# A change to a kernel

A Trainium2 kernel in raw Bass. Each change is traced through the code before it is run; then its result is given, and at the end why.

## The inputs

From the reference program:

~~~python
kernel_name = 'mk_gnn_ffn_d1_gnn_r8_e6a30b'
~~~

The reference program's inputs, by name, type and shape:

~~~text
x: float32 [6250, 256]
src: int32 [200000]
dst: int32 [200000]
L0_gnn_W: float32 [256, 256]
L0_gnn_b: float32 [256]
L0_ffn_W_gat: float32 [256, 16]
L0_ffn_att_src: float32 [4, 4]
L0_ffn_att_dst: float32 [4, 4]
L0_ffn_b_gat: float32 [16]
L0_ffn_ln_gamma: float32 [16]
L0_ffn_ln_beta: float32 [16]
L0_ffn_W1: float32 [4, 256, 512]
L0_ffn_b1: float32 [4, 512]
L0_ffn_W2: float32 [4, 512, 256]
L0_ffn_b2: float32 [4, 256]
L0_ffn_edge_index: int32 [2, 131072]
~~~

## The kernel

This version passes the check below. Parts that the changes do not touch are left out, as marked.

~~~python
import concourse.bass as bass
from concourse import mybir
from concourse.alu_op_type import AluOpType as ALU
from contextlib import ExitStack
F32 = mybir.dt.float32
BF16 = mybir.dt.bfloat16
I32 = mybir.dt.int32
ACT = mybir.ActivationFunctionType
AX = mybir.AxisListType
P = 128
KEY_BIAS = 0x10000000
FIELD = 0x1FFF
LOW_BITS = 7
EPS = 1e-5
NEG = -3.0e38
def sort_plan(width, by_column):
    steps, cur = [], 0
    levels = LOW_BITS + (width - 1).bit_length()
    def negated(k, t):
        g = t >> (k - LOW_BITS)
        return g % 2 == 0 and g != (width - 1) >> (k - LOW_BITS)
    def sign_changes(k):
        c = 1 << (k - 1 - LOW_BITS)
        change = [negated(k - 1, t) != negated(k, t) for t in range(width)]
        whole = 0
        while (whole + 1) * 4 * c <= width and change[whole * 4 * c:(whole + 1) * 4 * c] == [False] * c + [True] * 2 * c + [False] * c:
            whole += 1
        runs, t = [], whole * 4 * c
        while t < width:
            end = t
            while end < width and change[end]:
                end += 1
            if end > t:
                runs.append((t, end))
            t = max(end, t + 1)
        return c, whole, runs
    def add(kind, *what):
        nonlocal cur
        steps.append((kind, cur, *what))
        if kind != "flip":
            cur ^= 1
    for k in range(1, LOW_BITS + 1):
        for j in range(k - 1, -1, -1):
            add("low", 1 << j, j == k - 1)
    for k in range(LOW_BITS + 1, levels + 1):
        add("turn", "F")
        add("flip", *sign_changes(k))
        for j in range(k - LOW_BITS - 1, -1, -1):
            add("high", 1 << j)
        add("turn", "T")
        for j in range(LOW_BITS - 1, -1, -1):
            add("low", 1 << j, False)
    if by_column:
        add("turn", "F")
    return steps, cur
FIRST_W, SECOND_W, ROUTE_W = 512, 1088, 1088
PLANS = {"first": sort_plan(FIRST_W, True), "second": sort_plan(SECOND_W, True), "route": sort_plan(ROUTE_W, False)}
WIDTHS = {"first": FIRST_W, "second": SECOND_W, "route": ROUTE_W}
TURNS = {net: [s for s in PLANS[net][0] if s[0] == "turn"] for net in PLANS}
def gnn_ffn_kernel(nc, x, src, dst, gnn_W, gnn_b, W_gat, att_src, att_dst, b_gat, ln_gamma, ln_beta,
                   W1, b1, W2, b2, edge_index, out):
    N, D = x.shape
    E1 = src.shape[0]
    E2 = edge_index.shape[1]
    EXP, _, HID = W1.shape
    HEADS = att_src.shape[0]
    FEAT = HEADS * EXP
    ROW = FEAT + 2 * HEADS
    DX = D + ROW
    WX = DX + ROW
    NX = DX + 6
    KC = D // P
    FC = HID // P
    NB = -(-N // P)
    NBP = NB + 1
    TAIL = N - (NB - 1) * P
    CHUNKS = 2
    RAW_W = (500, 1101)
    MORE = 64
    C_E = (P * RAW_W[0], P * 1024 + MORE * (RAW_W[1] - 1024))
    C_COUNTED = (C_E[0], P * RAW_W[1])
    C_W = (FIRST_W, SECOND_W)
    assert sum(C_E) == E1
    WIN = 2
    G = WIN * P
    RING = 8
    PRING = 3
    ROWS_RING = 16
    RELEASE = 5
    LOADS = 4
    C_WINS = [-(-e // G) for e in C_E]
    C_STEPS = [w + NB - 1 for w in C_WINS]
    WIN_FROM, STEP_FROM = (0, C_WINS[0]), (0, C_STEPS[0])
    WINS, STEPS = sum(C_WINS), sum(C_STEPS)
    halves = lambda n: [(0, n)] if n <= 300 else [(0, n // 2), (n // 2, n)]
    STEP_PARTS = [halves(n) for n in C_STEPS]
    WIN_PARTS = [halves(n) for n in C_WINS]
    LAYS = [[(0, 0), (1, 0)] + [(stage, h) for h in range(len(STEP_PARTS[c])) for stage in (2, 3)]
            + [(4, h) for h in range(len(WIN_PARTS[c]))] for c in range(CHUNKS)]
    LAY_MAX = max(b - a for parts in STEP_PARTS + WIN_PARTS for a, b in parts)
    E2_W = E2 // P
    HQ = 10
    DIGITS_FROM, DIGITS_END = 64, 24
    ROUTE_MARKS = 98
    MARKS = NB
    GG = EXP - 1
    CHT = 4
    NCH = NB // CHT
    REST = NB - NCH * CHT
    GW = -(-(E2 + P * MARKS) // (P * GG * NCH))
    HCOLS = E2_W
    TG = GW * GG * NCH
    BLOCK_WAITS = 9
    NS = FEAT + HEADS
    NC = NS + HEADS + 1
    ctx = ExitStack()
    with ctx:
        dram = lambda n, s, d=F32: nc.dram_tensor(n, s, d, kind="Internal").ap()
        brow_d = dram("brow_d", (3, WX), BF16)
        keys2_d = dram("keys2_d", (P * ROUTE_W,), I32)
        h_d = dram("h_d", (NBP * P, DX))
        xT_d = dram("xT_d", (P, NBP, KC * P))
        tab_d = dram("tab_d", (P * NBP, ROW))
        y_d = dram("y_d", (NB * P, EXP, D))
        sums_d = dram("sums_d", (P * TG, ROW))
        def sb(name, shape, dt=F32):
            return ctx.enter_context(nc.sbuf_tensor(name, shape, dt))
        def sem(name):
            return ctx.enter_context(nc.semaphore(name))
        BLOCKS = {net: -(-WIDTHS[net] // P) for net in WIDTHS}
        T_W = {net: BLOCKS[net] * P for net in WIDTHS}
        SORT_AREA = max(2 * T_W["route"] + 2 * E2_W + FIRST_W * 2 + 2 * RAW_W[1] + C_STEPS[1] + 2 * HCOLS + STEPS, 11460)
        big = sb("big", [P, NBP * NX + SORT_AREA])
        nodes = big[:, 0:NBP * NX]
        nodes3 = nodes.rearrange("p (n c) -> p n c", c=NX)
        node_stats = nodes3[:, :, DX:NX]
        o = NBP * NX
        sortbuf = {net: [big[:, o:o + T_W[net]], big[:, o + T_W["route"]:o + T_W["route"] + T_W[net]]] for net in T_W}
        o += 2 * T_W["route"]
        r_src = big[:, o:o + E2_W].bitcast(I32)
        r_dst = big[:, o + E2_W:o + 2 * E2_W].bitcast(I32)
        o += 2 * E2_W
        key2 = big[:, o - 2 * E2_W:o - 2 * E2_W + TG + 1].bitcast(I32)
        raw_at = o
        edge_rows = big[:, raw_at:raw_at + 2 * FIRST_W + 2 * RAW_W[1]]
        ROWS_AT = (0, 2 * FIRST_W)
        rows_raw, cols_raw = [], []
        for c in range(CHUNKS):
            rows_raw.append(big[:, o:o + RAW_W[c]].bitcast(I32))
            cols_raw.append(big[:, o + (FIRST_W, RAW_W[1])[c]:o + (FIRST_W, RAW_W[1])[c] + RAW_W[c]].bitcast(I32))
            o += 2 * (FIRST_W, RAW_W[1])[c]
        tile_rows = [edge_rows[:, ROWS_AT[c]:ROWS_AT[c] + C_W[c]] for c in range(CHUNKS)]
        tile_cols = [edge_rows[:, ROWS_AT[c] + (FIRST_W, RAW_W[1])[c]:ROWS_AT[c] + (FIRST_W, RAW_W[1])[c] + C_W[c]].bitcast(I32)
                     for c in range(CHUNKS)]
        block_over = big[:, o:o + C_STEPS[1]]
        o += C_STEPS[1]
        dig_hi, dig_lo = big[:, o:o + HCOLS], big[:, o + HCOLS:o + 2 * HCOLS]
        o += 2 * HCOLS
        block_base = big[:, o:o + STEPS]
        o += STEPS
        assert o <= NBP * NX + SORT_AREA
        area = [NBP * NX]
        def over(*shape):
            size = 1
            for d in shape:
                size *= d
            columns = big[:, area[0]:area[0] + size]
            area[0] += size
            if len(shape) == 1:
                return columns
            if len(shape) == 2:
                return columns.rearrange("p (a b) -> p a b", a=shape[0])
            return columns.rearrange("p (a b c) -> p a b c", a=shape[0], b=shape[1])
        edge_ring = over(GG, GW, ROW)
        head_row = over(ROW)
        gat_slot = over(GG, GW).bitcast(I32)
        b_first, b_in, b_reset = over(GW), over(GW), over(GW)
        e_blk = over(GW, HEADS)
        m_run = over(GW + 1, HEADS)
        expo = over(GW, 2 * HEADS)
        keep = over(GW, HEADS)
        carry_dst, carry_sum = over(HEADS), over(NS)
        tails = over(4, NS)
        spill_lo = over(P)
        spill_hi = over(NB, NC)
        carried = over(NB, NC)
        m_carried, m_node = over(NB, HEADS), over(NB, HEADS)
        shares = over(2, NB, HEADS)
        row_vals = over(NC)
        nsum = over(NB, ROW)
        nw = [over(NB * FEAT) for _ in range(3)]
        nv = [over(NB) for _ in range(14)]
        score = [over(NB) for _ in range(EXP)]
        rank = [over(NB) for _ in range(EXP)]
        den = over(NB, HEADS)
        gate = over(EXP, NB)
        assert area[0] <= NBP * NX + SORT_AREA
        gathered = sb("gathered", [P, RING, WIN, DX])
        flat = gathered[:, :, :, :].rearrange("p r t c -> p (r t c)")
        hidden = flat[:, 0:2 * FC * CHT * P].rearrange("p (s f c) -> p s f c", s=2, f=FC)
        mid = sb("mid", [P, RING * WIN * P])
        onehot = mid[:, :].rearrange("p (r t c) -> p r t c", r=RING, t=WIN)
        junk = sb("junk", [P, RAW_W[1]], BF16)
        yst = mid[:, :].rearrange("p (s n c) -> p s n c", s=2, n=CHT)
        step_iota = sb("step_iota", [P, C_STEPS[1]])
        xn = flat[:, 0:4 * D].rearrange("p (u c) -> p u c", u=2)
        xT = flat[:, 4 * D:8 * D].rearrange("p (u c) -> p u c", u=2)
        hst = flat[:, 8 * D:8 * D + 4 * DX].rearrange("p (u t c) -> p u t c", u=2, t=2)
        wraw = flat[:, 8 * D + 4 * DX:10 * D + 4 * DX].rearrange("p (k c) -> p k c", k=KC)
        wt = flat[:, 10 * D + 4 * DX:10 * D + 4 * DX + KC * WX].rearrange("p (k c) -> p k c", k=KC)
        mark_iota = sb("mark_iota", [P, ROUTE_MARKS], I32)
        node_iota = sb("node_iota", [P, 64])
        step_rows = sb("step_rows", [P, ROWS_RING, WIN])
        split_all = sb("split_all", [P, P])
        ident = sb("ident", [P, P])
        iota_c = sb("iota_c", [P, P])
        tri = sb("tri", [P, P])
        ones = sb("ones", [P, P])
        iota_i = sb("iota_i", [P, 1], I32)
        bits = sb("bits", [P, 1], I32)
        sign = sb("sign", [P, 1])
        thr = sb("thr", [P, NBP])
        signsum = sb("signsum", [P, CHUNKS, NBP])
        zero_bf = sb("zero_bf", [P, P], BF16)
        oh_hi = sb("oh_hi", [P, HQ, 64], BF16)
        oh_lo = sb("oh_lo", [P, HQ, P], BF16)
        digit_axis = sb("digit_axis", [P, P])
        late = sb("late", [P, CHT * KC * P + NBP * ROW])
        wait_tab = late[0:1, 0:STEPS].bitcast(I32)
        ring_tab = late[32:33, 0:STEPS].bitcast(I32)
        node_tab = late[64:65, 0:STEPS].bitcast(I32)
        free_tab = late[96:97, 0:WINS].bitcast(I32)
        row_tab = late[0:1, STEPS:2 * STEPS].bitcast(I32)
        window_of = late[:, 2 * STEPS:2 * STEPS + LAY_MAX]
        assert 2 * STEPS + LAY_MAX <= CHT * KC * P + NBP * ROW
        xc = late[:, 0:CHT * KC * P].rearrange("p (n c) -> p n c", n=CHT)
        table = late[:, CHT * KC * P:].rearrange("p (n f) -> p n f", f=ROW)
        small = sb("small", [P, 16])
        small_i = sb("small_i", [P, 5], I32)
        end_idx = sb("end_idx", [P, 64], I32)
        histo = sb("histo", [P, 3, 65])
        last_row = sb("last_row", [P, P])
        edge_idx = sb("edge_idx", [P, TG], I32)
        starts = sb("starts", [P, TG + 1])
        inside = sb("inside", [P, TG + 1])
        stats = sb("stats", [P, NBP, 6])
        mv = sb("mv", [P, NBP, 2])
        std = sb("std", [P, NBP])
        rstd = sb("rstd", [P, NBP])
        brow = mid[0:1, 1216:1216 + 2 * WX].rearrange("p (a c) -> p a c", a=2)
        brow_parts = late[0:1, 0:3 * WX // 2].bitcast(BF16).rearrange("p (a c) -> p a c", a=3)
        bias3 = sb("bias3", [3, WX], BF16)
        ones_bf = sb("ones_bf", [3, P], BF16)
        bcol = sb("bcol", [P, KC])
        wg = sb("wg", [P, KC, ROW])
        att_w = sb("att_w", [P, KC, FEAT])
        att = sb("att", [P, 2, FEAT])
        gpar = sb("gpar", [P, 3, FEAT])
        weights = sb("weights", [P, EXP * (KC * HID + FC * D)])
        w1s = weights[:, 0:EXP * KC * HID].rearrange("p (e k f) -> p e k f", e=EXP, k=KC)
        w2s = weights[:, EXP * KC * HID:].rearrange("p (e k f) -> p e k f", e=EXP, k=FC)
        b1s = sb("b1s", [P, EXP, FC])
        b2s = sb("b2s", [1, EXP, D])
        tails_t = step_iota[0:NS, 0:4 * P].rearrange("p (a c) -> p a c", a=4)
        run_m = sb("run_m", [NS, P + 1])
        run_s = sb("run_s", [NS, P + 1])
        run_e = sb("run_e", [NS, 2, P])
        BANK_NODES = 512 // NC
        SPILL_PARTS = [(a, min(a + BANK_NODES, NB), at) for a, at in zip(range(0, NB, BANK_NODES), (6, 7, 0))]
        head_node = sb("head_node", [P, 2])
        head_i = sb("head_i", [P, 3], I32)
        ps = ctx.enter_context(nc.psum_tensor("ps", [P, 8 * 512], F32))
        bank = lambda b: ps[:, b * 512:(b + 1) * 512]
        h_banks = [ps[:, b * 512:(b + 2) * 512].rearrange("p (t c) -> p t c", t=2) for b in (2, 6)]
        ps_step = [bank(2 + j)[:, 0:DX] for j in range(PRING)]
        ps_hist = bank(6)[:, 0:64]
        ps_iota = bank(5)[:, 0:P]
        ps_tab = [bank(1), bank(7)]
        S = {}
        def s(name):
            if name not in S:
                S[name] = sem(name)
            return S[name]
        raw_in, w_in, w2_in = [s("raw_in0"), s("raw_in1")], s("w_in"), s("w2_in")
        X_PARTS = (0, 16, 32, 50)
# ... lines 286 to 299 left out
        tiles_ready, rows_ready, landed, slot_free = s("tiles_ready"), s("rows_ready"), s("landed"), s("slot_free")
        rows_in = [s(f"rows_in{j}") for j in range(RING)]
        onehot_ready, step_done, step_added = s("onehot_ready"), s("step_done"), s("step_added")
        digits_in, digit_ready, digit_done = s("digits_in"), s("digit_ready"), s("digit_done")
# ... lines 304 to 324 left out
        PAIR = 2 * EXP * D
        fin_slot = ([weights[:, q * PAIR:(q + 1) * PAIR] for q in range(EXP * (KC * HID + FC * D) // PAIR)]
                    + [flat[:, q * PAIR:(q + 1) * PAIR] for q in range(RING * WIN * D // PAIR)])
        fin_slot = [a.rearrange("p (t e c) -> p t e c", t=2, e=EXP) for a in fin_slot]
        FR = len(fin_slot)
        PAIRS = NB // 2
        assert PAIRS % FR == 0 and NB % 2 == 1
        fin_in = [s(f"fin_in{j}") for j in range(FR)]
        UNITS = NBP // 2
        FIRST_STEPS, FIRST_OUT = PLANS["first"]
        F_TURNS = len(TURNS["first"])
        EARLY_SIGNS, LAY_FROM = 36, F_TURNS - len(LAYS[0])
        def units_between(turn):
            level, to_low = divmod(turn, 2)
            if to_low:
                return 1 if level >= 3 else 0
            return 2 if level >= 5 else 1
# ... lines 342 to 346 left out
        STAT_FIRST, STAT_TILES = 16, 4
        stat_tiles = lambda gap: range(min(STAT_FIRST + STAT_TILES * gap, NBP), min(STAT_FIRST + STAT_TILES * (gap + 1), NBP))
        NORM_PARTS = X_PARTS
        VAR_GAP = {-(-(NORM_PARTS[m + 1] - STAT_FIRST) // STAT_TILES): m for m in (1, 2)}
        COST = {"low": 1.37, "high": 1.35, "flip": 0.5, "lay": 1.2, "tiles": 5.0, "keys": 4.0, "save": 0.3, "flags": 9.0}
        def place(entries, first, last):
            total = sum(COST.get(entry[0], 0.7) for _, entry in entries)
            where, at, spent = [], first, 0.0
            for net, entry in entries:
                at = max(at, first + int((last - first - 8) * spent / total))
                if entry[0] == "turn":
                    where.append((at, net, ("begin", *entry[1:])))
# ... lines 359 to 364 left out
                spent += COST.get(entry[0], 0.7)
            assert at <= last
            return where
        second = [("second", ("keys",))] + [("second", st) for st in PLANS["second"][0]]
        for n, lay in enumerate(LAYS[1]):
            second.insert(len(second) - 8 + n, ("second", ("lay", n)))
        second.append(("second", ("tiles",)))
        route = [("route", ("keys",))] + [("route", st) for st in PLANS["route"][0]] + [("route", ("save",)), ("route", ("flags",))]
        SIDE = place(second, RING, C_STEPS[0] - 20)
        SIDE += place(route, SIDE[-1][0] + 2, STEPS - 24)
        DVE_AT, PE_AT, ACT_AT = ([[] for _ in range(STEPS)] for _ in range(3))
        for at, net, entry in SIDE:
            if entry[0] in ("begin", "lay"):
                PE_AT[at - 3].append((net, entry))
            if entry[0] in ("begin", "save"):
                ACT_AT[at + 1].append((net, entry))
            DVE_AT[at].append((net, entry))
        chunk_of = lambda k: int(k >= STEP_FROM[1])
        load_start = lambda k: max(k // LOADS * LOADS, STEP_FROM[chunk_of(k)])
        starts_load = lambda k: load_start(k) == k
        load_count = lambda k: min(k // LOADS * LOADS + LOADS, STEP_FROM[chunk_of(k)] + C_STEPS[chunk_of(k)]) - k
        digit_steps = STEPS - DIGITS_END - DIGITS_FROM
        first_digit = lambda k: min(max(k - DIGITS_FROM, 0), digit_steps) * HCOLS // digit_steps
        digits_of = lambda k: range(first_digit(k), first_digit(k + 1))
        block = ctx.enter_context(nc.Block())
        @block.sync
        def _(sp):
            for c in range(1):
                sp.dma_start(rows_raw[0], src[0:C_E[0]].rearrange("(p t) -> p t", p=P)).then_inc(raw_in[0], 16)
                sp.dma_start(cols_raw[0], dst[0:C_E[0]].rearrange("(p t) -> p t", p=P)).then_inc(raw_in[0], 16)
            def load_x(m):
                a, b = X_PARTS[m], min(X_PARTS[m + 1], NB - 1)
                sp.dma_start(nodes3[:, a:b, 0:D], x[a * P:b * P, :].rearrange("(n p) c -> p n c", p=P)).then_inc(x_in[m], 16)
            load_x(0)
            sp.dma_start(wraw[:, :, :], gnn_W.rearrange("(k p) c -> p k c", p=P)).then_inc(w_in, 16)
            sp.dma_start(brow[:, 0, 0:D], gnn_b.rearrange("(a c) -> a c", a=1)).then_inc(w_in, 16)
            sp.dma_start(bcol[:, :], gnn_b.rearrange("(k p) -> p k", p=P), allow_slow_non_contiguous=True).then_inc(w_in, 16)
            sp.dma_start(wg[:, :, 0:FEAT], W_gat.rearrange("(k p) f -> p k f", p=P)).then_inc(wg_in, 16)
            for q, a in enumerate((att_src, att_dst)):
                sp.dma_start(att[:, q, :], a.rearrange("(o h) e -> o (h e)", o=1).to_broadcast([P, FEAT])).then_inc(wg_in, 16)
            load_x(1)
            sp.wait_ge(consts, 1)
            load_x(2)
            sp.dma_start(nodes3[0:TAIL, NB - 1, 0:D], x[(NB - 1) * P:N, :]).then_inc(x_in[2], 16)
            for raw, edges in ((rows_raw[1], src), (cols_raw[1], dst)):
                split = C_E[0] + P * 1024
                sp.dma_start(raw[:, 0:1024], edges[C_E[0]:split].rearrange("(p t) -> p t", p=P)).then_inc(raw_in[1], 16)
                sp.dma_start(raw[0:MORE, 1024:RAW_W[1]], edges[split:E1].rearrange("(p t) -> p t", p=MORE)).then_inc(raw_in[1], 16)
            e2 = edge_index.rearrange("a (p t) -> a p t", p=P)
            sp.dma_start(r_src, e2[0]).then_inc(raw2_in, 16)
            sp.dma_start(r_dst, e2[1]).then_inc(raw2_in, 16)
            for q, a in enumerate((b_gat, ln_gamma, ln_beta)):
                sp.dma_start(gpar[:, q, :], a.rearrange("(o f) -> o f", o=1).to_broadcast([P, FEAT])).then_inc(w2_in, 16)
            for e in range(EXP):
                sp.dma_start(w1s[:, e, :, :], W1[e].rearrange("(k p) f -> p k f", p=P)).then_inc(w2_in, 16)
                sp.dma_start(w2s[:, e, :, :], W2[e].rearrange("(k p) f -> p k f", p=P)).then_inc(w2_in, 16)
                sp.dma_start(b1s[:, e, :], b1[e].rearrange("(f p) -> p f", p=P), allow_slow_non_contiguous=True).then_inc(w2_in, 16)
            sp.wait_ge(bias_split, 1)
            sp.dma_start(brow_d.rearrange("(o a) c -> o a c", o=1), brow_parts[:, :, :]).then_inc(bias_stored, 16)
            sp.wait_ge(bias_stored, 16)
            sp.dma_start(bias3[:, :], brow_d[:, :]).then_inc(bias_in, 16)
            sp.dma_start(b2s[:, :, :], b2.rearrange("(o e) c -> o e c", o=1)).then_inc(w2_in, 16)
            h_u = h_d.rearrange("(u t p) c -> p u t c", t=2, p=P)
            def store_h(u, par):
                sp.wait_ge(h_copied, u + 1)
                sp.dma_start(h_u[:, bass.ds(u, 1), :, :].rearrange("p o t c -> p (o t) c"),
                             hst[:, par, :, :]).then_inc(h_stored[par], 16)
            with sp.Fori(0, UNITS // 2) as i:
                for par in range(2):
                    store_h(2 * i + par, par)
            store_h(UNITS - 1, 0)
            def note_window(i, j):
                sp.wait_ge(rows_in[j], 32 * i + 32)
                sp.sem_inc(landed, 1)
            def free_window(w):
                steps = sp.value_load(free_tab[0:1, bass.ds(w, 1)], min_val=1, max_val=STEPS)
                sp.wait_ge(step_done, steps)
                sp.sem_inc(slot_free, 1)
            sp.wait_ge(tab_ready, 1)
            for w in range(RING):
                note_window(0, w)
                if w >= RELEASE:
                    free_window(w - RELEASE)
            turn_over = (WIN_FROM[1] + RELEASE) // RING
            with sp.Fori(1, turn_over) as i:
                for j in range(RING):
                    note_window(i, j)
                    free_window(i * RING + j - RELEASE)
            for j in range(RING):
                w = turn_over * RING + j
                note_window(turn_over, j)
                if w - RELEASE == WIN_FROM[1]:
                    sp.wait_ge(tab_ready, 2)
                free_window(w - RELEASE)
            with sp.Fori(turn_over + 1, WINS // RING) as i:
                for j in range(RING):
                    note_window(i, j)
                    free_window(i * RING + j - RELEASE)
            for j in range(WINS % RING):
                note_window(WINS // RING, j)
                free_window(WINS - WINS % RING + j - RELEASE)
            sp.wait_ge(table_ready, 1)
            sp.dma_start(tab_d.rearrange("(p n) f -> p n f", p=P), table[:, :, :]).then_inc(table_stored, 16)
            def store_xT(u, par):
                sp.wait_ge(xT2_ready, u + 1)
                sp.dma_start(xT_d[:, bass.ds(2 * u, 2), :], xT[:, par, :].rearrange("p (t c) -> p t c", t=2)).then_inc(xT_stored[par], 16)
            with sp.Fori(0, UNITS // 2) as i:
                for par in range(2):
                    store_xT(2 * i + par, par)
            store_xT(UNITS - 1, 0)
            for par in range(2):
                sp.wait_ge(xT_stored[par], 16 * (UNITS // 2 + 1 - par))
            def load_chunk(start, tiles):
                sp.dma_start(xc[:, 0:tiles, :], xT_d[:, bass.ds(start, tiles), :]).then_inc(xc_in, 16)
            def expert_outputs(i, start, tiles, next_start, blocks):
                for e in range(EXP):
                    if e == EXP - 1 and next_start is not None:
                        sp.wait_ge(up_done, (i + 1) * EXP * FC)
                        load_chunk(next_start, CHT)
                    sp.wait_ge(y_copied, EXP * i + e + 1)
                    sp.dma_start(y_d[bass.ds(start * P, tiles * P), e, :].rearrange("(n p) c -> p n c", p=P),
                                 yst[:, e % 2, 0:tiles, :]).then_inc(y_stored[e % 2], 16)
                    if blocks and e < GG:
                        k = (i - 1) * GG + e
                        sp.wait_ge(block_summed, k + 1)
                        sp.dma_start(sums_d.rearrange("(p t) f -> p t f", p=P)[:, bass.ds(k * GW, GW), :],
                                     edge_ring[:, e, :, :]).then_inc(block_stored[e], 16)
            load_chunk(NCH * CHT, REST)
            expert_outputs(0, NCH * CHT, REST, 0, False)
            with sp.Fori(1, NCH) as i:
                expert_outputs(i, (i - 1) * CHT, CHT, i * CHT, True)
            expert_outputs(NCH, (NCH - 1) * CHT, CHT, None, True)
            for e in range(2):
                sp.wait_ge(y_stored[e], 16 * (NCH + 1) * EXP // 2)
            def load_final(q, j):
                sp.dma_start(fin_slot[j].rearrange("p t e c -> p t (e c)"),
                             y_d[bass.ds(q * 2 * P, 2 * P), :, :].rearrange("(t p) e c -> p t (e c)", p=P)).then_inc(fin_in[j], 16)
            def store_final(q):
                sp.wait_ge(fin_step, 2 * EXP * (q + 1))
                sp.dma_start(out[bass.ds(q * 2 * P, 2 * P), :].rearrange("(t p) c -> p t c", p=P),
                             nodes[:, bass.ds(q * 2 * NX, 2 * NX)].rearrange("p (t c) -> p t c", t=2)[:, :, 0:D]).then_inc(fin_out, 16)
            for j in range(FR):
                load_final(j, j)
            with sp.Fori(0, PAIRS // FR - 1) as i:
                for j in range(FR):
                    store_final(i * FR + j)
                    load_final((i + 1) * FR + j, j)
            for j in range(FR):
                store_final(PAIRS - FR + j)
                if j == 0:
                    sp.dma_start(fin_slot[0][0:TAIL, 0, :, :], y_d[(NB - 1) * P:N, :, :]).then_inc(fin_in[0], 16)
            sp.wait_ge(fin_step, (2 * PAIRS + 1) * EXP)
            sp.dma_start(out[(NB - 1) * P:N, :], nodes[0:TAIL, (NB - 1) * NX:(NB - 1) * NX + D]).then_inc(fin_out, 16)
            sp.wait_ge(fin_out, 16 * (PAIRS + 1))
        @block.gpsimd
        def _(pool):
            nc.gpsimd.memset(nodes[:, (NB - 1) * NX:NBP * NX], 0.0).then_inc(consts, 1)
            nc.gpsimd.memset(ident[:, :], 0.0).then_inc(consts, 1)
            nc.gpsimd.memset(tri[:, :], 1.0).then_inc(consts, 1)
            pool.wait_ge(consts, 3)
            nc.gpsimd.affine_select(out=ident[:, :], in_=ident[:, :], compare_op=ALU.not_equal, fill=1.0, base=0,
                                    pattern=[[-1, P]], channel_multiplier=1).then_inc(consts, 1)
            nc.gpsimd.affine_select(out=tri[:, :], in_=tri[:, :], compare_op=ALU.is_ge, fill=0.0, base=0,
                                    pattern=[[1, P]], channel_multiplier=-1).then_inc(consts, 1)
            nc.gpsimd.memset(ones[:, :], 1.0).then_inc(consts, 1)
            nc.gpsimd.memset(zero_bf[:, :], 0.0).then_inc(consts, 1)
            nc.gpsimd.iota(iota_i[:, :], [[0, 1]], base=0, channel_multiplier=1).then_inc(consts, 1)
            nc.gpsimd.iota(iota_c[:, :], [[1, P]], base=0, channel_multiplier=0,
                           allow_small_or_imprecise_dtypes=True).then_inc(consts, 1)
            nc.gpsimd.iota(thr[:, :], [[-P, NBP]], base=0, channel_multiplier=0,
                           allow_small_or_imprecise_dtypes=True).then_inc(consts, 1)
            nc.gpsimd.iota(step_iota[:, :], [[1, C_STEPS[1]]], base=0, channel_multiplier=0,
                           allow_small_or_imprecise_dtypes=True).then_inc(consts, 1)
            nc.gpsimd.iota(mark_iota[:, :], [[1, ROUTE_MARKS]], base=0, channel_multiplier=ROUTE_MARKS).then_inc(consts, 1)
            nc.gpsimd.iota(node_iota[:, :], [[P, 64]], base=0, channel_multiplier=1,
                           allow_small_or_imprecise_dtypes=True).then_inc(consts, 1)
            nc.gpsimd.memset(ones_bf[:, :], 1.0).then_inc(consts, 1)
            def normalise(u):
                par = u % 2
                pool.wait_ge(norm1_ready, sum(2 * u >= a for a in NORM_PARTS[:-1]))
                if u >= 2:
                    pool.wait_ge(xn_turned, u - 1)
                for t in range(2):
                    b = 2 * u + t
                    last = nc.gpsimd.tensor_scalar(xn[:, par, t * D:(t + 1) * D], nodes[:, b * NX:b * NX + D],
                                                   mv[:, b, 0:1], rstd[:, b:b + 1], ALU.subtract, ALU.mult)
                last.then_inc(xn_ready, 1)
            pool.wait_ge(wt_copied, 1)
            nc.gpsimd.tensor_copy(brow_parts[:, 0, :], brow[:, 0, :]).then_inc(bias_ready, 1)
            pool.wait_ge(bias_ready, 1)
            nc.gpsimd.tensor_tensor(brow[:, 1, :], brow[:, 0, :], brow_parts[:, 0, :], ALU.subtract).then_inc(bias_ready, 1)
            pool.wait_ge(bias_ready, 2)
            nc.gpsimd.tensor_copy(brow_parts[:, 1, :], brow[:, 1, :]).then_inc(bias_ready, 1)
            pool.wait_ge(bias_ready, 3)
            nc.gpsimd.tensor_tensor(brow[:, 0, :], brow[:, 1, :], brow_parts[:, 1, :], ALU.subtract).then_inc(bias_ready, 1)
            pool.wait_ge(bias_ready, 4)
            nc.gpsimd.tensor_copy(brow_parts[:, 2, :], brow[:, 0, :]).then_inc(bias_split, 1)
            for u in range(UNITS):
                normalise(u)
            for t in range(2):
                pool.wait_ge(h_stored[t], 16 * (UNITS // 2 + 1 - t))
            for c in range(CHUNKS):
                pool.wait_ge(tiles_ready, c + 1)
                for w in range(C_WINS[c]):
                    n = WIN_FROM[c] + w
                    if n >= RING:
                        pool.wait_ge(slot_free, n - RING + 1)
                    for t in range(WIN):
                        at = WIN * w + t
                        nc.gpsimd.indirect_dma_start(
                            gathered[:, n % RING, t, :], None, h_d[:, :],
                            bass.IndirectOffsetOnAxis(ap=tile_cols[c][:, at:at + 1], axis=0)).then_inc(rows_in[n % RING], 16)
            pool.wait_ge(table_stored, 16)
            pool.wait_ge(slot_ready, 1)
            nc.gpsimd.indirect_dma_start(
                head_row, None, tab_d[:, :], bass.IndirectOffsetOnAxis(ap=head_i[:, 0:1], axis=0)).then_inc(head_in, 16)
            def gather_block(i, g, first):
                pool.wait_ge(slot_ready, GG * i + g + 2)
                if not first:
                    pool.wait_ge(block_stored[g], 16 * i)
                pool.sem_inc(gathers_begun, 1)
                for q in range(GW):
                    nc.gpsimd.indirect_dma_start(
                        edge_ring[:, g, q, :], None, tab_d[:, :],
                        bass.IndirectOffsetOnAxis(ap=gat_slot[:, g, q:q + 1], axis=0)).then_inc(gat_in[g], 16)
            for g in range(GG):
                gather_block(0, g, True)
            with pool.Fori(1, NCH) as i:
                for g in range(GG):
                    gather_block(i, g, False)
            for g in range(GG):
                pool.wait_ge(block_stored[g], 16 * NCH)
            pool.wait_ge(ends_ready, 1)
            for n in range(NB):
                nc.gpsimd.indirect_dma_start(
                    nsum[:, n, :], None, sums_d[:, :],
                    bass.IndirectOffsetOnAxis(ap=end_idx[:, n:n + 1], axis=0)).then_inc(node_sums_in, 16)
        @block.scalar
        def _(act):
            turns_done = [0]
            def turn_copies(net, cur, way):
                to = sortbuf[net][1 - cur]
                act.wait_ge(turned, 2 * turns_done[0] + 1)
                turns_done[0] += 1
# ... lines 609 to 619 left out
            def count_signs(q):
                c, b = divmod(q, NBP)
                if q == 0 or q == NBP:
                    act.wait_ge(raw_in[c], 32 * (c + 1))
                    act.wait_ge(consts, 16)
                if q:
                    act.wait_ge(sums_ready, q)
                nc.scalar.activation(junk[:, 0:RAW_W[c]], rows_raw[c], ACT.Sign, bias=thr[:, b:b + 1],
                                     accum_out=signsum[:, c, b:b + 1]).then_inc(sums_ready, 1)
            def deviations(m):
                a, b = NORM_PARTS[m], NORM_PARTS[m + 1]
                act.wait_ge(var1_ready, m + 1)
                nc.scalar.activation(std[:, a:b], mv[:, a:b, 1], ACT.Sqrt).then_inc(std1_ready, 1)
            def copy_xT(u):
                act.wait_ge(xn_turned, u + 1)
                if u >= 2:
                    act.wait_ge(h_done, u - 1)
                nc.scalar.activation(xT[:, u % 2, :], bank(4 + u % 2), ACT.Copy).then_inc(xT_ready, 1)
            def copy_h(u):
                par = u % 2
                act.wait_ge(h_done, u + 1)
                if u >= 2:
                    act.wait_ge(h_stored[par], 8 * (u - par))
                nc.scalar.activation(nodes3[:, 2 * u:2 * u + 2, D:DX], h_banks[par][:, :, DX:WX], ACT.Copy)
                nc.scalar.activation(hst[:, par, :, :], h_banks[par][:, :, 0:DX], ACT.Copy).then_inc(h_copied, 1)
            def unit(u):
                copy_xT(u)
                if u:
                    copy_h(u - 1)
# ... lines 649 to 671 left out
            def reload_keys():
                act.wait_ge(keys2_ready, 1)
                out_keys = sortbuf["route"][PLANS["route"][1]].bitcast(I32)
                act.dma_start(keys2_d[0:P * 1024].rearrange("(b q p) -> q b p", q=P, p=P),
                              out_keys[:, 0:1024].rearrange("q (b p) -> q b p", p=P)).then_inc(keys2_stored, 16)
                act.dma_start(keys2_d[P * 1024:P * ROUTE_W].rearrange("(q p) -> q p", p=P),
                              out_keys[0:ROUTE_W - 1024, 1024:1024 + P]).then_inc(keys2_stored, 16)
                act.wait_ge(keys2_stored, 32)
                halo = bass.AP(tensor=keys2_d.tensor, offset=0, ap=[[TG, P], [1, TG + 1]])
                act.dma_start(key2, halo).then_inc(keys2_in, 16)
            rows_at = [None]
            def rows_of_step(k):
                if k == STEP_FROM[1]:
                    act.wait_ge(tab_ready, 2)
                if k >= ROWS_RING:
                    act.wait_ge(onehot_ready, k - ROWS_RING + 1)
                if starts_load(k):
                    n = load_count(k)
                    rows_at[:] = nc.values_load_multi_w_load_instructions(
                        row_tab[0:1, k:k + n], engines=(mybir.EngineType.Activation,), min_val=0, max_val=ROWS_AT[1] + C_W[1] - WIN,
                        skip_runtime_bounds_check_because="the table holds clamped columns")[1]
                nc.scalar.activation(step_rows[:, k % ROWS_RING, :], edge_rows[:, bass.ds(rows_at[k - load_start(k)], WIN)], ACT.Copy).then_inc(rows_ready, 1)
            def digit(q):
                if q >= HQ:
                    act.wait_ge(digit_done, q + 1 - HQ)
                nc.scalar.activation(oh_hi[:, q % HQ, :], digit_axis[:, 0:64], ACT.Sign, bias=dig_hi[:, q:q + 1])
                nc.scalar.activation(oh_lo[:, q % HQ, :], digit_axis[:, :], ACT.Sign, bias=dig_lo[:, q:q + 1]).then_inc(digit_ready, 1)
            AHEAD = 8
# ... lines 700 to 718 left out
            def copy_xT2(u, par, first):
                act.wait_ge(xn2_turned, u + 1)
                if not first:
                    act.wait_ge(xT_stored[par], 8 * (u - par))
                nc.scalar.activation(xT[:, par, :], bank(4 + par), ACT.Copy).then_inc(xT2_ready, 1)
# ... lines 724 to 757 left out
        def _(pe):
# ... lines 759 to 779 left out
            def turn_x(u, par, ready, turned_x, first, until):
                pe.wait_ge(ready, u + 1)
                if not first:
                    pe.wait_ge(until, u - 1)
                for t in range(2 * KC):
                    last = nc.tensor.transpose(bank(4 + par)[:, t * P:(t + 1) * P], xn[:, par, t * P:(t + 1) * P], ident[:, :])
                last.then_inc(turned_x, 1)
            def multiply_h(u, par, first):
                pe.wait_ge(xT_ready, u + 1)
                if not first:
                    pe.wait_ge(h_copied, u - 1)
                for t in range(2):
                    o = h_banks[par][:, t, 0:WX]
                    for k in range(KC):
                        at = (t * KC + k) * P
                        nc.tensor.matmul(o, xT[:, par, at:at + P], wt[:, k, :], start=(k == 0), stop=False)
                    last = nc.tensor.matmul(o, ones_bf[:, :], bias3[:, :], start=False, stop=True)
                last.then_inc(h_done, 1)
# ... lines 798 to 837 left out
            def unit(u):
                turn_x(u, u % 2, xn_ready, xn_turned, u < 2, xT_ready)
                if u == 1:
                    pe.wait_ge(bias_in, 16)
                if u:
                    multiply_h(u - 1, (u - 1) % 2, u < 3)
# ... lines 844 to 854 left out
            def step(k):
                if k == STEP_FROM[1]:
                    pe.wait_ge(tab_ready, 2)
                windows = pe.value_load(wait_tab[0:1, k:k + 1], min_val=1, max_val=WINS)
                slot = pe.value_load(ring_tab[0:1, k:k + 1], min_val=0, max_val=(RING - 1) * WIN * DX)
                pe.wait_ge(onehot_ready, k + 1)
                if k >= PRING:
                    pe.wait_ge(step_added, k + 1 - PRING)
                pe.wait_ge(landed, windows)
                for t in range(WIN):
                    last = nc.tensor.matmul(ps_step[k % PRING], onehot[:, k % RING, t, :], flat[:, bass.ds(slot + t * DX, DX)],
                                            start=(t == 0), stop=(t == WIN - 1))
                last.then_inc(step_done, 1)
            def digit(q):
                pe.wait_ge(digit_ready, q + 1)
                nc.tensor.matmul(ps_hist, oh_lo[:, q % HQ, :], oh_hi[:, q % HQ, :], start=False, stop=False).then_inc(digit_done, 1)
# ... lines 871 to 889 left out
            def expert_chunk(i, tiles, first):
                T = tiles * P
# ... lines 892 to 925 left out
        def _(dve):
            V = nc.vector
            n = [0]
            def done(ins):
                n[0] += 1
                ins.then_inc(vec, 1)
                dve.wait_ge(vec, n[0])
            turns_done = [0]
            def sort_step(net, which):
# ... lines 935 to 947 left out
                elif kind == "low":
# ... lines 949 to 954 left out
                    V.tensor_tensor(tlo, lo, hi, ALU.min)
                    done(V.tensor_tensor(thi, lo, hi, ALU.max))
                elif kind == "high":
                    d, = what
                    whole = width // (2 * d) * 2 * d
                    last = None
                    if whole:
# ... lines 962 to 964 left out
                        V.tensor_tensor(tlo, lo, hi, ALU.min)
                        last = V.tensor_tensor(thi, lo, hi, ALU.max)
                    pairs_left = max(width - whole - d, 0)
                    if pairs_left:
                        lo, hi = frm[:, whole:whole + pairs_left], frm[:, whole + d:whole + d + pairs_left]
                        V.tensor_tensor(to[:, whole:whole + pairs_left], lo, hi, ALU.min)
                        last = V.tensor_tensor(to[:, whole + d:whole + d + pairs_left], lo, hi, ALU.max)
                    alone = whole + pairs_left, min(whole + d, width)
                    if alone[0] < alone[1]:
                        last = V.tensor_copy(to[:, alone[0]:alone[1]], frm[:, alone[0]:alone[1]])
                    done(last)
            def turn_begin():
                dve.sem_inc(sort_ready, 1)
            def turn_end(net, cur, way):
                to = sortbuf[net][1 - cur]
                turns_done[0] += 1
                dve.wait_ge(turned, 2 * turns_done[0])
                if net == "first":
                    done(V.tensor_copy(to[:, 256:512], bank(1)[:, 0:256]))
                dve.wait_ge(turn_copied, turns_done[0])
            def layer_stats():
                dve.wait_ge(stats_in, C_STEPS[1] + 1)
                for b in range(NBP):
                    last = V.bn_aggr(mv[:, b, :], node_stats[:, b, :])
                done(last)
                done(V.tensor_scalar_add(mv[:, :, 1], mv[:, :, 1], EPS))
                dve.sem_inc(var_ready, 1)
# ... lines 992 to 1017 left out
            def chunk_tiles(c):
                net = ("first", "second")[c]
                at = PLANS[net][1]
                width = C_W[c]
                srt, oth = sortbuf[net][at].bitcast(I32)[:, 0:width], sortbuf[net][1 - at].bitcast(I32)[:, 0:width]
                done(V.tensor_scalar(oth, srt, 13, FIELD, ALU.logical_shift_right, ALU.bitwise_and))
                V.tensor_copy(tile_rows[c], oth)
                done(V.tensor_scalar(srt, srt, FIELD, None, ALU.bitwise_and))
                done(V.tensor_scalar_min(tile_cols[c], srt, N - 1))
                dve.sem_inc(tiles_ready, 1)
            def lay_steps(c, n):
# ... lines 1029 to 1049 left out
                elif stage == 1:
                    done(V.tensor_copy(small[0:NB, 4:5], tab[0:NB, 2:3]))
                    done(V.tensor_scalar(block_over[0:NB, 0:C_STEPS[c]], step_iota[0:NB, 0:C_STEPS[c]], small[0:NB, 4:5], None, ALU.is_ge))
                    dve.sem_inc(steps_ready, 1)
                elif stage == 2:
# ... lines 1055 to 1057 left out
                elif stage == 3:
                    w = window_of[:, 0:b - a]
                    done(V.scalar_tensor_tensor(out=w, in0=step_iota[:, a:b], scalar=1.0, in1=tab[:, 0:b - a], op0=ALU.mult, op1=ALU.subtract))
                    done(V.tensor_scalar(w, w, float(C_WINS[c] - 1), float(WIN_FROM[c]), ALU.min, ALU.add))
                    V.tensor_scalar_add(wait_tab[:, k], w[0:1, :], 1.0)
                    V.tensor_scalar(row_tab[:, k], w[0:1, :], float(WIN), float(ROWS_AT[c] - WIN * WIN_FROM[c]), ALU.mult, ALU.add)
                    done(V.tensor_copy(ring_tab[:, k], w[32:33, :]))
                    done(V.tensor_scalar(ring_tab[:, k], ring_tab[:, k], RING - 1, None, ALU.bitwise_and))
                    done(V.tensor_scalar(ring_tab[:, k], ring_tab[:, k], float(WIN * DX), None, ALU.mult))
                    if half == len(STEP_PARTS[c]) - 1:
                        wins = C_WINS[c]
                        done(V.tensor_scalar(block_over[0:NB, 0:wins], step_iota[0:NB, 0:wins], small[0:NB, 9:10], None, ALU.is_ge))
                    dve.sem_inc(steps_ready, 1)
                else:
                    wins = slice(WIN_FROM[c] + a, WIN_FROM[c] + b)
                    done(V.scalar_tensor_tensor(out=free_tab[:, wins], in0=step_iota[96:97, a:b], scalar=float(STEP_FROM[c] + 1),
                                                in1=tab[96:97, 0:b - a], op0=ALU.add, op1=ALU.add))
                    if b == C_WINS[c]:
                        end = WIN_FROM[c] + b
                        done(V.memset(free_tab[:, end - 1:end], STEP_FROM[c] + C_STEPS[c]))
                    dve.sem_inc(steps_ready, 1)
                    if b == C_WINS[c]:
                        dve.sem_inc(tab_ready, 1)
            def attention_weights():
                dve.wait_ge(wg_in, 48)
                for q in range(2):
                    done(V.tensor_tensor(att_w[:, :, :], wg[:, :, 0:FEAT], att[:, q, :].unsqueeze(1).to_broadcast([P, KC, FEAT]), ALU.mult))
                    last = V.tensor_reduce(wg[:, :, FEAT + q * HEADS:FEAT + (q + 1) * HEADS],
                                           att_w[:, :, :].rearrange("p k (h e) -> p k h e", h=HEADS), axis=AX.X, op=ALU.add)
                    if q == 0:
                        done(last)
                last.then_inc(wg_ready, 1)
            def centre_weights():
                dve.wait_ge(wg_summed, 1)
                V.scalar_tensor_tensor(out=wg[:, :, :], in0=bank(6)[:, 0:ROW].unsqueeze(1).to_broadcast([P, KC, ROW]), scalar=-1.0 / D,
                                       in1=wg[:, :, :], op0=ALU.mult, op1=ALU.add).then_inc(wg_ready, 1)
            def tile_stats(tiles):
                last = None
                for b in tiles:
                    last = V.bn_stats(stats[:, b, :], nodes[:, b * NX:b * NX + D])
                return last
            def variances(m):
                a, b = NORM_PARTS[m], NORM_PARTS[m + 1]
                V.tensor_scalar_add(mv[:, a:b, 1], mv[:, a:b, 1], EPS).then_inc(var1_ready, 1)
            def deviations(m):
                a, b = NORM_PARTS[m], NORM_PARTS[m + 1]
                dve.wait_ge(std1_ready, m + 1)
                V.reciprocal(rstd[:, a:b], std[:, a:b]).then_inc(norm1_ready, 1)
# ... lines 1106 to 1152 left out
            def route_keys():
                f0 = sortbuf["route"][0]
                s0 = f0.bitcast(I32)
                V.memset(s0[:, E2_W:T_W["route"]], KEY_BIAS | 0x63FFDFFF)
                done(V.scalar_tensor_tensor(out=r_src, in0=r_dst, scalar=14, in1=r_src,
                                            op0=ALU.logical_shift_left, op1=ALU.bitwise_or))
                V.tensor_scalar(s0[:, 0:E2_W], r_src, KEY_BIAS | 0x2000, None, ALU.bitwise_or)
                marks = s0[0:MORE, E2_W:E2_W + ROUTE_MARKS]
                done(V.scalar_tensor_tensor(out=marks, in0=mark_iota[0:MORE, :], scalar=14, in1=mark_iota[0:MORE, :],
                                            op0=ALU.logical_shift_left, op1=ALU.bitwise_or))
                done(V.tensor_scalar(marks, marks, KEY_BIAS, None, ALU.bitwise_or))
                done(V.tensor_scalar(f0, f0, sign[:, 0:1], None, ALU.mult))
# ... lines 1165 to 1180 left out
            def spread(k):
                dve.wait_ge(rows_ready, k + 1)
                if k >= RING:
                    dve.wait_ge(step_done, k + 1 - RING)
                V.scalar_tensor_tensor(out=onehot[:, k % RING, :, :], in0=ps_iota.unsqueeze(1).to_broadcast([P, WIN, P]),
                                       scalar=block_base[:, k:k + 1],
                                       in1=step_rows[:, k % ROWS_RING, :].unsqueeze(2).to_broadcast([P, WIN, P]),
                                       op0=ALU.add, op1=ALU.is_equal).then_inc(onehot_ready, 1)
            nodes_at, last_col = [None], [None]
            def block_stats(k):
                dve.wait_ge(step_added, k + 1)
                V.bn_stats(nodes[:, bass.ds(last_col[0] + DX, 6)], nodes[:, bass.ds(last_col[0], D)]).then_inc(stats_in, 1)
# ... lines 1193 to 1206 left out
            def over_features(a):
                return a.unsqueeze(2).to_broadcast([P, NBP, ROW])
# ... lines 1209 to 1257 left out
            def normalise(u, par, first):
                if not first:
                    dve.wait_ge(xn2_turned, u - 1)
                for t in range(2):
                    last = V.tensor_scalar(xn[:, par, t * D:(t + 1) * D], nodes[:, bass.ds((2 * u + t) * NX, D)],
                                           mv[:, bass.ds(2 * u + t, 1), 0:1].rearrange("p a b -> p (a b)"),
                                           rstd[:, bass.ds(2 * u + t, 1)], ALU.subtract, ALU.mult)
                last.then_inc(xn2_ready, 1)
# ... lines 1266 to 1276 left out
            V.tensor_tensor(end_idx[:, :], ends_at, node_iota[:, :], ALU.add).then_inc(ends_ready, 1)
            V.tensor_reduce(small[:, 0:1], starts[:, 0:TG], axis=AX.X, op=ALU.max)
            done(V.tensor_reduce(small[:, 1:2], starts[:, 1:TG + 1], axis=AX.X, op=ALU.max))
            V.tensor_scalar(small[:, 2:3], small[:, 0:1], NEG, None, ALU.mult)
            V.tensor_scalar(small[:, 3:4], small[:, 0:1], -1.0, 1.0, ALU.mult, ALU.add)
# ... lines 1282 to 1292 left out
            def router_block(i, g, more):
                k = i * GG + g
                waits = [0]
                def after(ins):
                    waits[0] += 1
                    ins.then_inc(block_steps, 1)
                    dve.wait_ge(block_steps, k * BLOCK_WAITS + waits[0])
# ... lines 1300 to 1311 left out
                after(V.tensor_tensor(e_blk, e_blk, rows[:, :, FEAT:FEAT + HEADS], ALU.add))
                after(V.scalar_tensor_tensor(out=e_blk, in0=e_blk, scalar=0.2, in1=e_blk, op0=ALU.mult, op1=ALU.max))
                for h in range(HEADS):
                    last = V.tensor_tensor_scan(m_run[:, 1:GW + 1, h], b_reset, e_blk[:, :, h], m_run[:, 0, h:h + 1], ALU.add, ALU.max)
                after(last)
                V.tensor_tensor(expo[:, :, 0:HEADS], e_blk, m_run[:, 1:GW + 1, :], ALU.subtract)
# ... lines 1318 to 1345 left out
            done(V.tensor_copy(tails_t[:, :, :].rearrange("p a c -> p (a c)"), bank(4)[0:NS, :]))
            done(V.tensor_tensor_scan(run_m[:, 1:P + 1], tails_t[:, 2, :], tails_t[:, 1, :], NEG, ALU.add, ALU.max))
            V.tensor_tensor(run_e[:, 0, :], tails_t[:, 1, :], run_m[:, 1:P + 1], ALU.subtract)
            V.tensor_tensor(run_e[:, 1, :], run_m[:, 0:P], run_m[:, 1:P + 1], ALU.subtract).then_inc(run_expo, 1)
# ... lines 1350 to 1370 left out
            over_f = lambda a: a.unsqueeze(2).to_broadcast([P, NB, FEAT])
            done(V.tensor_tensor(m_node, nsum[:, :, NS:ROW], m_carried, ALU.max))
            V.tensor_tensor(shares[:, 0, :, :], nsum[:, :, NS:ROW], m_node, ALU.subtract)
            V.tensor_tensor(shares[:, 1, :, :], m_carried, m_node, ALU.subtract).then_inc(share_expo, 1)
# ... lines 1375 to 1407 left out
            for a in range(EXP):
                for b in range(a + 1, EXP):
                    done(V.tensor_tensor(nv[0], score[a], score[b], ALU.is_ge))
                    V.tensor_tensor(rank[b], rank[b], nv[0], ALU.add)
                    done(V.tensor_tensor(rank[a], rank[a], nv[0], ALU.subtract))
            V.tensor_tensor(nv[0], score[0], score[1], ALU.max)
            done(V.tensor_tensor(nv[1], score[2], score[3], ALU.max))
            done(V.tensor_tensor(nv[0], nv[0], nv[1], ALU.max))
            done(V.scalar_tensor_tensor(out=nv[12], in0=rank[0], scalar=1.0, in1=score[0], op0=ALU.is_equal, op1=ALU.mult))
            for e in range(1, EXP):
# ... lines 1418 to 1428 left out
            def combine(q, j, n_in, rows, tiles):
                dve.wait_ge(fin_in[j], 16 * n_in)
                for e in range(EXP):
                    for t in range(tiles):
                        if e:
                            dve.wait_ge(fin_step, q * 2 * EXP + (e - 1) * tiles + t + 1)
                        x1 = nodes[0:rows, bass.ds((2 * q + t) * NX, D)]
                        V.scalar_tensor_tensor(out=x1, in0=fin_slot[j][0:rows, t, e, :], scalar=gate[0:rows, e, bass.ds(2 * q + t, 1)],
                                               in1=x1, op0=ALU.mult, op1=ALU.add).then_inc(fin_step, 1)
# ... lines 1438 to 1441 left out
_INS = ["x", "src", "dst", "L0_gnn_W", "L0_gnn_b", "L0_ffn_W_gat", "L0_ffn_att_src", "L0_ffn_att_dst", "L0_ffn_b_gat",
        "L0_ffn_ln_gamma", "L0_ffn_ln_beta", "L0_ffn_W1", "L0_ffn_b1", "L0_ffn_W2", "L0_ffn_b2", "L0_ffn_edge_index"]
def kernel(**inputs):
# ... lines 1445 to 1450 left out
    for name in _INS:
        a = _np.ascontiguousarray(inputs[name])
        arrays[f"in_{name}"] = a
        args.append(nc.dram_tensor(f"in_{name}", a.shape, _mybir.dt.from_np(a.dtype), kind="ExternalInput").ap())
    shape = inputs["x"].shape
    out = nc.dram_tensor("out_0", shape, _mybir.dt.float32, kind="ExternalOutput").ap()
# ... lines 1457 to 1460 left out
~~~

## The check

Each version is built for the chip and then run in the instruction-level simulator with its race detector on. The run must end, and the outputs must be finite and agree with the reference within bounds. A version can fail by a data race, a semaphore race, a deadlock, NaN or inf, wrong values, a read of memory that it has not written, or a refusal by the build. The simulator fills memory that was never written with NaN and refuses most reads of bytes that still belong to an earlier tile.

## Change 1, to the kernel above

~~~diff
--- before.py
+++ after.py
@@ -81,12 +81,12 @@
     C_COUNTED = (C_E[0], P * RAW_W[1])
     C_W = (FIRST_W, SECOND_W)
     assert sum(C_E) == E1
-    WIN = 2
+    WIN = 4
     G = WIN * P
-    RING = 8
+    RING = 4
     PRING = 3
     ROWS_RING = 16
-    RELEASE = 5
+    RELEASE = 3
     LOADS = 4
     C_WINS = [-(-e // G) for e in C_E]
     C_STEPS = [w + NB - 1 for w in C_WINS]
@@ -202,7 +202,7 @@
         onehot = mid[:, :].rearrange("p (r t c) -> p r t c", r=RING, t=WIN)
         junk = sb("junk", [P, RAW_W[1]], BF16)
         yst = mid[:, :].rearrange("p (s n c) -> p s n c", s=2, n=CHT)
-        step_iota = sb("step_iota", [P, C_STEPS[1]])
+        step_iota = sb("step_iota", [P, max(C_STEPS[1], 4 * P)])
         xn = flat[:, 0:4 * D].rearrange("p (u c) -> p u c", u=2)
         xT = flat[:, 4 * D:8 * D].rearrange("p (u c) -> p u c", u=2)
         hst = flat[:, 8 * D:8 * D + 4 * DX].rearrange("p (u t c) -> p u t c", u=2, t=2)
@@ -533,7 +533,7 @@
                            allow_small_or_imprecise_dtypes=True).then_inc(consts, 1)
             nc.gpsimd.iota(thr[:, :], [[-P, NBP]], base=0, channel_multiplier=0,
                            allow_small_or_imprecise_dtypes=True).then_inc(consts, 1)
-            nc.gpsimd.iota(step_iota[:, :], [[1, C_STEPS[1]]], base=0, channel_multiplier=0,
+            nc.gpsimd.iota(step_iota[:, 0:C_STEPS[1]], [[1, C_STEPS[1]]], base=0, channel_multiplier=0,
                            allow_small_or_imprecise_dtypes=True).then_inc(consts, 1)
             nc.gpsimd.iota(mark_iota[:, :], [[1, ROUTE_MARKS]], base=0, channel_multiplier=ROUTE_MARKS).then_inc(consts, 1)
             nc.gpsimd.iota(node_iota[:, :], [[P, 64]], base=0, channel_multiplier=1,
~~~

### Trace

1. The hunks, in order.
   - Hunk 1: WIN 2→4, RING 8→4 and RELEASE 5→3. This touches G, C_WINS, C_STEPS, the `gathered` slots, `onehot`, `step_rows`, the four tables, `rows_in[j]`, `slot_free` and `landed`.
   - Hunk 2: `step_iota` becomes max(C_STEPS[1], 512) columns.
   - Hunk 3: the iota fills only `0:C_STEPS[1]`.

2. Sizes. X_PARTS ends at 50, so NBP=50 and NB=49. C_E = 64000 and 131072+64·77 = 136000. With G=512, C_WINS = 125 and 266, C_STEPS = 173 and 314, WINS=391 and STEPS=487 (before: 250/532, 298/580, 782, 878). RING·WIN stays 16, so `gathered`, `mid`, `flat` and `fin_slot` keep their sizes. A `gathered` slot is now 4·DX and a `onehot` slot 512 columns.

3. Does a row window leave its tile? Chunk 0 ends at column 125·4=500 of 512, chunk 1 at 266·4=1064 of 1088. `row_tab` and `step_rows` both scale by WIN, which closes this.

4. Do the `ring_tab` values fit? `RING - 1` = 3 is a valid mask, and the largest product is 3·4·DX, equal to the `max_val` of PE's `slot` load. The last tile read ends at 16·DX, the end of `flat`.

5. Is `step_iota` wide enough? `tails_t` takes `0:4 * P` = 512 columns, while C_STEPS[1] is now 314, so the max supplies them. Columns 314..511 are not filled by the iota. The printed lays read at most 314, and the copy from `bank(4)[0:NS, :]` writes all 512 of `tails_t` before its scans read them.

6. Do the tables split properly? 173, 125 and 266 each give one part, 314 gives two. LAYS[1] falls from 8 entries to 7. LAY_MAX is 266 and 2·487+266 = 1240 fits in `late`. The remaining lay lines are left out.

7. Does `spread` reuse `onehot` safely? At k=4 it waits for `step_done` ≥ 1, so step 0's matmuls have finished with slot 0. At k=486 it waits for 483. PE also reads `k % RING`, so the slots agree.

8. Do the SP loops cover every window? turn_over = (125+3)//4 = 32. The first loop notes windows up to 127 and frees up to 124. Then w=128 gives w−3 = 125 = WIN_FROM[1], so the `tab_ready` 2 wait falls at j=0. The next loop notes 132..387, and the tail notes 388..390 and frees 385..387. Coverage is complete.

9. Can gathers and frees block each other? Pool at n=4 waits for `slot_free` ≥ 1, which SP gives after noting window 3 and seeing window 0's steps done. At n=390 it waits for 387, given when SP frees window 386 at w=389. Window 389 was issued before that, so this arithmetic makes no cycle. The side-work ordering within DVE, PE and ACT is partly left out and cannot be decided.

10. What does one window add to `rows_in`? Pool runs `for t in range(WIN)` with `.then_inc(rows_in[n % RING], 16)`, so one window now adds 4·16 = 64. SP still has `sp.wait_ge(rows_in[j], 32 * i + 32)`. With WIN=2 that threshold was exactly the complete window; 32 is not derived from WIN.

11. First trip, j=0, i=0: four gathers are issued with no wait between them, and the wait asks for 32 of their 64. The Trainium skill's DMA page says a DMA's semaphore is advanced by engines that finish independently, and that in-flight DMAs sharing one semaphore can fill the count for each other. So 32 can be met by increments of any of the four gathers, and does not mean that a particular two landed.

12. Later trips. At i=1 the wait is 64, already reached by window 0 alone, so window 4 can be noted before it is gathered. At i=32 it asks for 1056, where complete landing through that window is 33·64 = 2112. At i=97, j=0 it asks for 3136 against 98·64 = 6272.

13. Does another wait protect PE? `pe.wait_ge(landed, windows)` sees only SP's `sp.sem_inc(landed, 1)`, which follows the faulty wait. PE then reads all four tiles of `flat[:, bass.ds(slot + t * DX, DX)]`, so tiles 2 and 3 can still be in flight. No printed line closes this; a data race on `gathered` follows.

14. Forecast: the ambiguous `rows_in` wait is certain in form from window 0, since four unordered increments of 16 can meet a wait for 32. It comes before the PE read that depends on it. A semaphore race is expected first, with the data race on `gathered` as the close alternative.

Verdict before the run: it fails with a semaphore race (chance of passing: 3 in 100).

### Result

The version failed with a semaphore race.

~~~text
SemaphoreRace: SP (I-120) waits for semaphore $139 rows_in0 >= 32, which can be met by Pool (I-912) (incremented it to 16), Pool (I-915) (incremented it to 32) and also by Pool (I-918) (incremented it to 48), Pool (I-921) (incremented it to 64): on hardware the wait may pass after either.
~~~

## Trying a fix

Steps 10 and 11 found it: SP's wait for `rows_in0 >= 32` counts two of Pool's four gathers, I-912, I-915, I-918 and I-921, which raise it to 64. The repair must derive the threshold from WIN; no other printed wait on `rows_in` exists.

~~~diff
--- before.py
+++ after.py
@@ -435,5 +435,5 @@
             store_h(UNITS - 1, 0)
             def note_window(i, j):
-                sp.wait_ge(rows_in[j], 32 * i + 32)
+                sp.wait_ge(rows_in[j], 16 * WIN * i + 16 * WIN)
                 sp.sem_inc(landed, 1)
             def free_window(w):
~~~

The wait becomes 64 for window 0 and 6272 at i=97, each the full count, and `slot_free` holds the slot's next gathers back until after it. `landed` then means all four tiles are present. The remaining risk is the shorter ring: DVE may run only four steps ahead of PE while PE takes side work three steps early, and left-out lay lines may assume the old window size. A pass is likely, but not certain. Chance of passing: 72 in 100.

The patched version passed the check.

The run confirms that waiting for the full 16·WIN per window ends the semaphore race and that the shorter ring neither deadlocks nor gives wrong values in the simulator; the patched version was not run on a chip. The patch cures the fault and adds no more order than needed: SP waits for the four gathers whose tiles PE reads, and the larger windows of change 1 stay. The forecast's doubt about left-out lay lines was a guess, and the check found no fault there.

## Why change 1 failed

The deciding rule comes from the message and the Trainium skill's DMA page: in-flight DMAs sharing a semaphore can fill its count for each other, so only the full total proves that all have landed. Before the change two gathers added exactly the 32 that SP asked for, so the literal was the full total. After it, the increments of the third and fourth gathers are ordered neither after SP's wait nor, across the DMA engines, after those that the wait counts.

On a chip the results could be wrong (not run): after 32, SP raises `landed`, and PE's matmuls read all four tiles of the `gathered` slot while some may still be in flight.

The trace in hindsight. Steps 10 and 11 decided it. The check reported the semaphore race that step 14 put first; the data race of step 13 would follow from the same wait. The patched version, which asks for the full 64·98 = 6272 at i = 97, j = 0, does not have it. Its pass also settles, for the simulator only, the doubts left open in steps 6 and 9 about the left-out lay lines and the order of the side work. Step 1 speaks of four tables, but five printed ones take their length from `STEPS` or `WINS`, `node_tab` among them; the verdict does not turn on it.

To carry over. When a change alters how many DMAs fill one ring slot, recompute every wait threshold on that slot's semaphore, including literal ones such as `32 * i + 32` that the constant does not feed. A wait that counts DMA increments may leave an increment uncounted only where that increment is ordered after the wait or after the increments that it counts.
